# A change to a kernel

A Trainium2 kernel in Tile. Each change is traced through the code before it is run; then its result is given, and at the end why.

## The inputs

From the reference program:

~~~python
kernel_name = 'mk_adaln_ffn_d2_seqx_r4_dd6d52'
~~~

The reference program's inputs, by name, type and shape:

~~~text
x: float32 [128, 64, 1024]
cond_128: float32 [128, 128]
fside_S_0: float32 [64]
L0_cond_W0: float32 [128, 128]
L0_cond_b0: float32 [128]
L0_cond_W1: float32 [128, 128]
L0_cond_b1: float32 [128]
L0_cond_W2: float32 [128, 8]
L0_cond_b2: float32 [8]
L0_cond_weight: float32 [8, 64, 64, 1]
L0_cond_bias_k: float32 [8, 64]
L0_ffn_A: float32 [1024, 128]
L0_ffn_B: float32 [1024, 128]
L0_ffn_bias: float32 [1024]
L1_cond_weight: float32 [64, 16, 9]
L1_cond_c_weight: float32 [64, 128]
L1_ffn_W_up: float32 [1024, 1024]
L1_ffn_gate_w: float32 [4, 1024]
L1_ffn_expert_bias: float32 [4]
L1_ffn_lora_A: float32 [4, 8, 1024]
L1_ffn_lora_B: float32 [4, 1024, 8]
~~~

## The kernel

This version passes the check below.

~~~python
from contextlib import ExitStack
import numpy as np
import concourse.bass as bass
import concourse.tile as tile
from concourse import mybir
from concourse.masks import make_identity
from concourse._compat import with_exitstack
F32 = mybir.dt.float32
AF = mybir.ActivationFunctionType
ALU = mybir.AluOpType
AX = mybir.AxisListType
PSUM = bass.MemoryType.PSUM
P = 128
NB, CH, L = 128, 64, 1024
NPAIR = NB // 2
GP = 2
NG = NPAIR // GP
NC = L // P
Q = 8
GC = 16
NGC = CH // GC
BG = 2 * NGC
PAD = 4
E, R = 4, 8
ER = E * R
GL = E + ER
COLS = ((0, 340), (340, 342), (682, 342))
NX = 3
NBD = 3
FIRST = 4
PK = tuple(np.cumsum([0, P, P, 1, 1, P, 8, 8, CH, CH, E]).tolist())
@with_exitstack
def block(ctx: ExitStack, tc: tile.TileContext, a: dict, out: bass.AP):
    nc = tc.nc
    const = ctx.enter_context(tc.tile_pool(name="const", bufs=1))
    xpool = ctx.enter_context(tc.tile_pool(name="xpool", bufs=7))
    xtp = ctx.enter_context(tc.tile_pool(name="xtp", bufs=4))
    ps = ctx.enter_context(tc.tile_pool(name="ps", bufs=4, space=PSUM))
    psb = ctx.enter_context(tc.tile_pool(name="psb", bufs=1, space=PSUM))
    ps1 = ctx.enter_context(tc.tile_pool(name="ps1", bufs=1, space=PSUM))
    xbp = ctx.enter_context(tc.tile_pool(name="xbp", bufs=2))
    x1d = ctx.enter_context(tc.tile_pool(name="x1d", bufs=NX, space=bass.MemoryType.DRAM))
    bcp = ctx.enter_context(tc.tile_pool(name="bcp", bufs=3))
    z0p = ctx.enter_context(tc.tile_pool(name="z0p", bufs=2))
    cvp = ctx.enter_context(tc.tile_pool(name="cvp", bufs=1))
    ytp = ctx.enter_context(tc.tile_pool(name="ytp", bufs=2))
    sp = ctx.enter_context(tc.tile_pool(name="sp", bufs=2))
    dram = ctx.enter_context(tc.tile_pool(name="dram", bufs=1, space=bass.MemoryType.DRAM))
    ET = mybir.EngineType
    ctx.enter_context(tc.manual_schedule(engines={ET.PE, ET.Pool, ET.SP, ET.Activation, ET.DVE}))
    def bank(name):
        return ps.tile([P, 512], F32, tag="bank", name=name)
    def loaded(name, shape, src=None, pool=const, eng=nc.sync):
        t = pool.tile(shape, F32, tag=name, name=name)
        eng.dma_start(t, a[name] if src is None else src)
        return t
    ident = const.tile([P, P], F32, name="ident")
    make_identity(nc, ident)
    xs, xts, bds, bcs = {}, {}, {}, {}
    def load_x(pr, eng=nc.gpsimd):
        xts[pr] = xtp.tile([P, NC, P], F32, tag="xt", name=f"xt{pr}")
        xs[pr] = xpool.tile([P, L], F32, tag="x", name=f"x{pr}")
        eng.dma_start(xts[pr], a["xt"][pr])
        eng.dma_start(xs[pr], a["x"][pr])
    BD = []
    for i in range(NBD):
        t = const.tile([P, GP, 2, CH], F32, name=f"bd{i}")
        nc.vector.memset(t, 0.0)
        BD.append(t)
    pk = const.tile([P, PK[-1]], F32, name="pk")
    nc.sync.dma_start(pk[:, : PK[4]], a["pk"][:, : PK[4]])
    nc.sync.dma_start(pk[:, PK[4] :], a["pk"][:, PK[4] :])
    condT, w0, b0, b1, w1, w2, b2, cwT, fs, ebias = (pk[:, f:t] for f, t in zip(PK, PK[1:]))
    warm = const.tile([P, 1], F32, name="warm")
    nc.vector.memset(warm, 0.0)
    nc.scalar.activation(warm, warm, AF.Gelu)
    bk = loaded("bias_k", [8, CH])
    bt = loaded("B", [P, NC, P])
    load_x(0, nc.sync)
    at = loaded("AT", [P, L])
    wk = loaded("wk", [P, 8, 2, CH], eng=nc.scalar)
    fbias = loaded("ffn_bias", [P, L], a["ffn_bias"].unsqueeze(0).partition_broadcast(P), eng=nc.scalar)
    wups = []
    def load_wup(k, eng):
        first, n = COLS[k]
        cols = slice(first + GL if k else 0, first + GL + n)
        wups.append(const.tile([P, NC, cols.stop - cols.start], F32, name=f"wup{k}"))
        eng.dma_start(wups[k], a["wup"][:, :, cols])
    X = []
    for i in range(NX):
        t = cvp.tile([P, BG, P + 1], F32, tag=f"X{i}", name=f"X{i}")
        nc.gpsimd.memset(t[0 : P // 2, :, 0:1], 0.0)
        nc.gpsimd.memset(t[P // 2 : P, :, P : P + 1], 0.0)
        X.append(t)
    att = const.tile([P, 4, 32], F32, name="att")
    nc.gpsimd.memset(att, 0.0)
    ones = const.tile([P, P], F32, name="ones")
    nc.gpsimd.memset(ones, 1.0)
    rank = const.tile([P, E], F32, name="rank")
    for e in range(E):
        nc.gpsimd.memset(rank[:, e : e + 1], float(E - e))
    sel = const.tile([P, FIRST, CH, 2], F32, name="sel")
    nc.vector.tensor_copy(
        sel,
        ident[:, : 2 * FIRST].rearrange("p (t b) -> p t b", b=2).unsqueeze(2).to_broadcast([P, FIRST, CH, 2]),
    )
    aggd = dram.tile([NB, CH, CH], F32, name="aggd")
    smalld = dram.tile([NB, 2, CH], F32, name="smalld")
    def load_cond(g):
        if g * GP >= FIRST:
            bds[g] = BD[g % NBD]
            for b in range(2):
                nc.sync.dma_start(
                    bds[g].rearrange("(r two) t b o -> two r t b o", two=2)[b, :, :, b, :],
                    aggd.rearrange("(t two) r o -> two r t o", two=2)[b, :, g * GP : (g + 1) * GP],
                )
        bcs[g] = bcp.tile([P, GP, 2, 2, CH], F32, tag="bc", name=f"bc{g}")
        nc.sync.dma_start(
            bcs[g].rearrange("p t b k o -> p (t b k o)"),
            smalld[2 * g * GP : 2 * (g + 1) * GP]
            .rearrange("b k o -> (b k o)")
            .unsqueeze(0)
            .partition_broadcast(P),
        )
    def mlp(w, h, b, name):
        p = bank(f"p{name}")
        nc.tensor.matmul(p[:, :NB], w, h, start=True, stop=True)
        o = const.tile([P, NB], F32, tag=name, name=name)
        nc.scalar.activation(o, p[:, :NB], AF.Gelu, bias=b)
        return o
    def condition():
        h = mlp(w1, mlp(w0, condT, b0, "h0"), b1, "h1")
        p = bank("plogit")
        nc.tensor.matmul(p[:, :8], h, w2, start=True, stop=True)
        lg = const.tile([P, 8], F32, name="lg0")
        nc.vector.tensor_tensor(lg, p[:, :8], b2, ALU.add)
        nmx = const.tile([P, 1], F32, name="nmx")
        nc.vector.tensor_reduce(nmx, lg, AX.X, ALU.max, negate=True)
        ex = const.tile([P, 8], F32, name="ex")
        nc.scalar.activation(ex, lg, AF.Exp, bias=nmx)
        sm = const.tile([P, 1], F32, name="sm")
        nc.vector.tensor_reduce(sm, ex, AX.X, ALU.add)
        rs = const.tile([P, 1], F32, name="rs")
        nc.vector.reciprocal(rs, sm)
        nc.vector.tensor_scalar(att[:, :, :8], ex.unsqueeze(1).to_broadcast([P, 4, 8]), rs, None, ALU.mult)
    def turn_att():
        p = bank("pattT")
        nc.tensor.transpose(p[:, :P], att.rearrange("p j k -> p (j k)"), ident)
        nc.scalar.copy(attT, p[:, :P])
    bred = const.tile([P, P], F32, name="bred")
    def b_sums():
        p = bank("pbsum")
        nc.tensor.matmul(p[:8, :P], ones[:, :8], bred, start=True, stop=True)
        nc.tensor.matmul(p[:, P : P + 1], bred, ones[:, :1], start=True, stop=True)
        nc.scalar.copy(bs8, p[:8, :P])
        nc.scalar.copy(bsum, p[:, P : P + 1])
    attx, bdx, mv = {}, {}, {}
    def own_att(pr):
        p = bank(f"pattx{pr}")
        nc.tensor.matmul(p[:, :8], sel[:, pr].rearrange("p o b -> p (o b)"), att[:, 0, :8], start=True, stop=True)
        attx[pr] = const.tile([P, 8], F32, name=f"attx{pr}")
        nc.vector.tensor_copy(attx[pr], p[:, :8])
    def own_bias(pr):
        mv[pr] = const.tile([8, 2, CH], F32, name=f"mv{pr}")
        for b in range(2):
            nc.scalar.activation(mv[pr][:, b], bk, AF.Copy, scale=attT[:8, 2 * pr + b : 2 * pr + b + 1])
    def own_bd(pr):
        bdx[pr] = const.tile([P, 2, CH], F32, name=f"bdx{pr}")
        for k in range(8):
            w = attx[pr][:, k : k + 1]
            if k == 0:
                nc.vector.tensor_scalar(bdx[pr], wk[:, k], w, None, ALU.mult)
            else:
                nc.vector.scalar_tensor_tensor(bdx[pr], wk[:, k], w, bdx[pr], ALU.mult, ALU.add)
    bs8 = const.tile([8, P], F32, name="bs8")
    attT = const.tile([P, NB], F32, name="attT")
    bsum = const.tile([P, 1], F32, name="bsum")
    def condition_rest():
        p = bank("psmall")
        nc.tensor.matmul(p[:, :CH], attT[:8, :], bk, start=True, stop=True)
        nc.tensor.matmul(p[:, CH : 2 * CH], condT, cwT, start=True, stop=True)
        small = const.tile([NB, 2, CH], F32, name="small")
        nc.scalar.copy(small[:, 0], p[:, :CH])
        nc.vector.tensor_tensor(small[:, 1], p[:, CH : 2 * CH], fs, ALU.add)
        return small
    def agg_all():
        agg = const.tile([NB, 4, 2, 512], F32, name="agg")
        for h in range(2):
            ps4 = [bank(f"pagg{h}_{j}") for j in range(4)]
            for j in range(4):
                rows = slice(32 * j, 32 * (j + 1))
                nc.tensor.matmul(ps4[j], attT[rows, :], wa[rows, h], start=True, stop=True)
            for j in range(4):
                if j % 2:
                    nc.scalar.copy(agg[:, j, h], ps4[j])
                else:
                    nc.vector.tensor_copy(agg[:, j, h], ps4[j])
        nc.sync.dma_start(aggd.rearrange("b i o -> b (i o)"), agg.rearrange("b j h n -> b (j h n)"))
    xbs, z0s, yts, opened = {}, {}, {}, {}
    def layer0_in(pr):
        xt = xts.pop(pr)
        pxb = bank(f"pxb{pr}")
        for c in range(NC):
            nc.tensor.matmul(pxb[:, :P], xt[:, c, :], bt[:, c, :], start=(c == 0), stop=(c == NC - 1))
        xb = xbp.tile([P, P], F32, tag="xb", name=f"xb{pr}")
        nc.scalar.copy(xb, pxb[:, :P])
        xbs[pr] = xb
    def layer0_mix(pr):
        g, t = pr // GP, pr % GP
        own = pr < FIRST
        pz = bank(f"pz{pr}")
        bd = bdx[pr] if own else bds[g][:, t]
        nc.tensor.matmul(pz[:, :P], xbs.pop(pr), bd.rearrange("p b o -> p (b o)"), start=True, stop=not own)
        z0 = z0p.tile([P, P], F32, tag="z0", name=f"z0_{pr}")
        to = z0.rearrange("k (o b) -> k b o", b=2)
        pzv = pz[:, :P].rearrange("k (b o) -> k b o", b=2)
        if own:
            nc.tensor.matmul(pz[:, :P], bs8, mv[pr].rearrange("k b o -> k (b o)"), start=False, stop=True)
            nc.scalar.copy(to, pzv)
        else:
            nc.vector.scalar_tensor_tensor(to, bcs[g][:, t, :, 0, :], bsum, pzv, ALU.mult, ALU.add)
        z0s[pr] = z0
    def layer0_out(pr, cond=None):
        x, z0 = xs[pr], z0s.pop(pr)
        xt = X[pr % NX]
        d = x1d.tile([Q, P, P], F32, tag="x1d", name=f"x1d{pr}")
        dv = d.rearrange("q (c g) m -> (q c) g m", g=BG)
        h = P // 2
        for hf in range(2):
            cols = slice(hf * 512, (hf + 1) * 512)
            qs = slice(hf * Q // 2, (hf + 1) * Q // 2)
            pd = bank(f"pd{pr}_{hf}")
            nc.tensor.matmul(pd, z0, at[:, cols], start=True, stop=True)
            nc.vector.tensor_tensor(x[:, cols], pd, x[:, cols], ALU.add)
            nc.sync.dma_start(
                d[qs].rearrange("q r m -> r q m"), x[:, cols].rearrange("r (q m) -> r q m", m=P)
            )
        if cond is not None:
            nc.sync.dma_start(smalld, cond)
        nc.sync.dma_start(xt[h:, :, :P], dv[:h])
        nc.sync.dma_start(xt[:h, :, 1 : P + 1], dv[h:])
    def conv(pr, batches=(0, 1)):
        xt = X[pr % NX]
        if 0 in batches:
            yts[pr] = ytp.tile([P, Q, P], F32, tag="yt", name=f"yt{pr}")
        yt = yts[pr]
        for b in batches:
            pc = bank(f"pc{pr}_{b}")
            for g in range(NGC):
                for s in range(2):
                    nc.tensor.matmul(
                        pc[:, g * P : (g + 1) * P],
                        xt[:, 2 * g + b, s : s + P],
                        ws[:, g, s, :],
                        start=(s == 0),
                        stop=(s == 1),
                    )
            nc.vector.tensor_tensor(
                yt.rearrange("m q (o g two) -> m two g q o", two=2, g=NGC)[:, b],
                pc.rearrange("m (g q o) -> m g q o", g=NGC, q=Q),
                bcs[pr // GP][:, pr % GP, b, 1, :]
                .rearrange("m (g o) -> m g o", g=NGC)
                .unsqueeze(2)
                .to_broadcast([P, NGC, Q, GC]),
                ALU.add,
            )
    def ffn_bank(pr, k):
        x, yt = xs[pr], yts[pr]
        first, n = COLS[k]
        of = GL if k == 0 else 0
        if k == 0:
            opened[pr] = [
                psb.tile([P, 512], F32, tag="base0", name=f"pb0_{pr}"),
                psb.tile([P, 2, 512], F32, tag="base", name=f"pb{pr}"),
            ]
        pb = opened[pr][0] if k == 0 else opened[pr][1][:, k - 1]
        for c in range(NC):
            nc.tensor.matmul(
                pb[:, : of + n], yt[:, c, :], wups[k][:, c], start=(c == 0), stop=(c == NC - 1 and k == 0)
            )
        if k:
            return
        lg = sp.tile([P, E], F32, tag="lg", name=f"lg{pr}")
        nc.vector.tensor_tensor(lg, pb[:, :E], ebias, ALU.add)
        mx = sp.tile([P, 1], F32, tag="mx", name=f"mx{pr}")
        nc.vector.tensor_reduce(mx, lg, AX.X, ALU.max)
        sc = sp.tile([P, E], F32, tag="sc", name=f"sc{pr}")
        nc.vector.scalar_tensor_tensor(sc, lg, mx, rank, ALU.is_equal, ALU.mult)
        ms = sp.tile([P, 1], F32, tag="ms", name=f"ms{pr}")
        nc.vector.tensor_reduce(ms, sc, AX.X, ALU.max)
        oh = sp.tile([P, E], F32, tag="oh", name=f"oh{pr}")
        nc.vector.tensor_scalar(oh, sc, ms, None, ALU.is_equal)
        zm = sp.tile([P, 3, E, R], F32, tag="zm", name=f"zm{pr}")
        for j in range(3):
            nc.vector.tensor_tensor(
                zm[:, j],
                pb[:, E:GL].rearrange("p (e r) -> p e r", e=E),
                oh.unsqueeze(2).to_broadcast([P, E, R]),
                ALU.mult,
            )
        nc.vector.tensor_tensor(x[:, :n], pb[:, GL : GL + n], x[:, :n], ALU.add)
        opened[pr].append(zm)
    def ffn_turn(pr):
        zm = opened[pr].pop()
        pzt = ps1.tile([3 * ER, P], F32, tag="zt", name=f"pzt{pr}")
        nc.tensor.transpose(pzt, zm.rearrange("p k e r -> p (k e r)"), ident)
        zt = sp.tile([3 * ER, P], F32, tag="zts", name=f"zt{pr}")
        nc.scalar.copy(zt, pzt)
        opened[pr].append(zt)
    def ffn_out(pr):
        x = xs.pop(pr)
        _, pb, zt = opened.pop(pr)
        del yts[pr]
        pl = bank(f"pl{pr}")
        for k, (first, n) in enumerate(COLS):
            rows = slice(k * ER, (k + 1) * ER)
            to = pb[:, k - 1, :n] if k else pl[:, :n]
            nc.tensor.matmul(to, zt[rows, :], lb[rows, :n], start=(k == 0), stop=True)
        n = COLS[0][1]
        nc.vector.tensor_tensor(x[:, :n], pl[:, :n], x[:, :n], ALU.add)
        xv = x[:, n:].rearrange("p (k c) -> p k c", k=2)
        nc.vector.tensor_tensor(xv, pb[:, :, : COLS[1][1]], xv, ALU.add)
        nc.sync.dma_start(out[pr], x)
    def add_fbias(pr, eng):
        eng.tensor_tensor(xs[pr], xs[pr], fbias, ALU.add)
    condition()
    nc.vector.tensor_reduce(bred, bt.rearrange("p c k -> p k c"), AX.X, ALU.add)
    ws = loaded("ws", [P, NGC, 2, P], eng=nc.scalar)
    own_att(0)
    turn_att()
    own_bias(0)
    layer0_in(0)
    b_sums()
    own_bd(0)
    add_fbias(0, nc.vector)
    layer0_mix(0)
    load_wup(0, nc.scalar)
    small = condition_rest()
    layer0_out(0, small)
    load_cond(0)
    load_wup(1, nc.sync)
    load_x(1, nc.sync)
    load_wup(2, nc.sync)
    lb = loaded("lb", [3 * ER, COLS[1][1]])
    for pr in range(1, FIRST):
        own_att(pr)
        own_bias(pr)
        own_bd(pr)
    add_fbias(1, nc.gpsimd)
    load_x(2)
    load_x(3)
    wa = loaded("wa", [P, 2, 512], eng=nc.gpsimd)
    conv(0)
    for pr in range(NPAIR):
        ahead, more = pr + 2, pr + 1 < NPAIR
        if pr + 4 < NPAIR:
            load_x(pr + 4)
        if pr % GP == 0 and pr + GP < NPAIR and pr:
            load_cond(pr // GP + 1)
        if ahead < NPAIR:
            add_fbias(ahead, nc.gpsimd)
        ffn_bank(pr, 0)
        if pr == 0:
            layer0_in(1)
            layer0_mix(1)
            layer0_out(1)
            load_cond(1)
        ffn_bank(pr, 1)
        ffn_turn(pr)
        ffn_bank(pr, 2)
        ffn_out(pr)
        if pr == 1:
            agg_all()
        if ahead < NPAIR:
            layer0_in(ahead)
        if more:
            conv(pr + 1, (0,))
        if ahead < NPAIR:
            layer0_mix(ahead)
        if more:
            conv(pr + 1, (1,))
        if ahead < NPAIR:
            layer0_out(ahead)
def _by_rows(v):
    v = v.reshape(2, NGC, GC, *v.shape[2:])
    return np.moveaxis(v, (2, 1, 0), (0, 1, 2)).reshape(P, *v.shape[3:])
def _by_channel(w, axis):
    return np.take(w, np.arange(CH).reshape(NGC, GC).T.ravel(), axis)
def _phased(w):
    return w.reshape(*w.shape[:-1], P, Q).swapaxes(-1, -2).reshape(w.shape)
def _rows(w):
    n = w.shape[0]
    return _phased(w).T.reshape(Q, P, n).transpose(1, 0, 2)
def _banks(w):
    n = COLS[1][1]
    return np.concatenate([np.pad(w[:, f : f + k], ((0, 0), (0, n - k))) for f, k in COLS])
def _taps(w):
    ws = np.zeros((Q, GC, NGC, 2, Q, GC), w.dtype)
    for g in range(NGC):
        own = w[g * GC : (g + 1) * GC]
        for s in range(2):
            for p in range(Q):
                for q in range(Q):
                    k = Q * s + p - q
                    if 0 <= k < w.shape[2]:
                        ws[p, :, g, s, q, :] = own[:, :, k].T
    return ws.reshape(P, NGC, 2, P)
def kernel(**inputs):
    import concourse.bacc as bacc
    from concourse.bass_utils import run_bass_kernel_spmd
    i = {k: np.asarray(v) for k, v in inputs.items()}
    x = _phased(np.stack([_by_rows(i["x"][2 * t : 2 * t + 2]) for t in range(NPAIR)]))
    w = _by_channel(_by_channel(i["L0_cond_weight"][..., 0], 1), 2).transpose(2, 0, 1)[..., None]
    lora_a = i["L1_ffn_lora_A"].reshape(ER, L)
    arrays = {
        "x": x,
        "xt": x.reshape(NPAIR, P, NC, P).transpose(0, 3, 2, 1),
        "pk": np.concatenate(
            [
                i["cond_128"].T,
                i["L0_cond_W0"],
                i["L0_cond_b0"][:, None],
                i["L0_cond_b1"][:, None],
                i["L0_cond_W1"],
                i["L0_cond_W2"],
                np.tile(i["L0_cond_b2"], (P, 1)),
                i["L1_cond_c_weight"].T,
                np.tile(i["fside_S_0"], (P, 1)),
                np.tile(i["L1_ffn_expert_bias"], (P, 1)),
            ],
            1,
        ),
        "wk": np.stack(
            [np.pad(w, ((0, 0),) * 3 + ((b, 1 - b),)) for b in range(2)], 1
        ).reshape(P, 8, CH, 2).swapaxes(2, 3),
        "wa": np.pad(
            w[..., 0].swapaxes(0, 1).reshape(8, 4, 1024).swapaxes(0, 1), ((0, 0), (0, 24), (0, 0))
        ).reshape(P, 2, 512),
        "bias_k": _by_channel(i["L0_cond_bias_k"], 1),
        "AT": _phased(i["L0_ffn_A"].T),
        "B": _rows(i["L0_ffn_B"].T),
        "ffn_bias": _phased(i["L0_ffn_bias"]),
        "ws": _taps(i["L1_cond_weight"]),
        "wup": np.concatenate(
            [_rows(np.concatenate([i["L1_ffn_gate_w"], lora_a])), _phased(_rows(i["L1_ffn_W_up"]))], -1
        ),
        "lb": _banks(_phased(i["L1_ffn_lora_B"].transpose(0, 2, 1).reshape(ER, L))),
    }
    arrays = {k: np.ascontiguousarray(v) for k, v in arrays.items()}
    nc = bacc.Bacc("TRN2", target_bir_lowering=False, num_devices=1)
    aps = {
        k: nc.dram_tensor(f"in_{k}", v.shape, mybir.dt.from_np(v.dtype), kind="ExternalInput").ap()
        for k, v in arrays.items()
    }
    out = nc.dram_tensor("out", (NPAIR, P, L), F32, kind="ExternalOutput").ap()
    with tile.TileContext(nc) as tc:
        block(tc, aps, out)
    r = run_bass_kernel_spmd(nc, [{f"in_{k}": v for k, v in arrays.items()}], core_ids=[0])
    got = r.results[0]["out"].reshape(NPAIR, GC, NGC, 2, Q, P)
    return np.ascontiguousarray(got.transpose(0, 3, 2, 1, 5, 4)).reshape(NB, CH, L)
~~~

## The check

Each version is built for the chip and then run in the instruction-level simulator with its race detector on. The run must end, and the outputs must be finite and agree with the reference within bounds. A version can fail by a data race, a semaphore race, a deadlock, NaN or inf, wrong values, a read of memory that it has not written, or a refusal by the build. The simulator fills memory that was never written with NaN and refuses most reads of bytes that still belong to an earlier tile. Tile gives a tile its slot at its first write; tiles of one tag take their slots in the order in which the code first writes them, while other ready work may be reordered; a deadlock over slots is found when the kernel is built. The race detector takes semaphore waits and drains, with what follows from them, as order. Queue order serves between TensorE's matmuls and transposes, except in the row-tile case below; on another engine it does not order a compute instruction's write after an earlier compute instruction's read, whatever the distance. It also counts as data races, when nothing orders them, two engines on one PSUM bank and 32-partition quadrant, reads included; two matmuls from different row tiles of one tiling mode into one bank and quadrant; and two Pool instructions in which different Q7 cores both read or both write the same 16 partitions, the cores being counted from each operand's start partition. A wait on an engine's compute instruction covers its earlier compute instructions. Most reads of SBUF or PSUM bytes last written under another tensor's name are refused, padding included.

## Change 1, to the kernel above

~~~diff
--- before.py
+++ after.py
@@ -24,20 +24,21 @@
 E, R = 4, 8
 ER = E * R
 GL = E + ER
-COLS = ((0, 340), (340, 342), (682, 342))
+HC = NC // 2
+N = 512
+GT = 64
 NX = 3
 NBD = 3
-FIRST = 4
+FIRST = 6
 PK = tuple(np.cumsum([0, P, P, 1, 1, P, 8, 8, CH, CH, E]).tolist())
 @with_exitstack
 def block(ctx: ExitStack, tc: tile.TileContext, a: dict, out: bass.AP):
     nc = tc.nc
     const = ctx.enter_context(tc.tile_pool(name="const", bufs=1))
-    xpool = ctx.enter_context(tc.tile_pool(name="xpool", bufs=7))
-    xtp = ctx.enter_context(tc.tile_pool(name="xtp", bufs=4))
+    xpool = ctx.enter_context(tc.tile_pool(name="xpool", bufs=8))
+    xtp = ctx.enter_context(tc.tile_pool(name="xtp", bufs=3))
     ps = ctx.enter_context(tc.tile_pool(name="ps", bufs=4, space=PSUM))
     psb = ctx.enter_context(tc.tile_pool(name="psb", bufs=1, space=PSUM))
-    ps1 = ctx.enter_context(tc.tile_pool(name="ps1", bufs=1, space=PSUM))
     xbp = ctx.enter_context(tc.tile_pool(name="xbp", bufs=2))
     x1d = ctx.enter_context(tc.tile_pool(name="x1d", bufs=NX, space=bass.MemoryType.DRAM))
     bcp = ctx.enter_context(tc.tile_pool(name="bcp", bufs=3))
@@ -45,13 +46,15 @@
     cvp = ctx.enter_context(tc.tile_pool(name="cvp", bufs=1))
     ytp = ctx.enter_context(tc.tile_pool(name="ytp", bufs=2))
     sp = ctx.enter_context(tc.tile_pool(name="sp", bufs=2))
+    sums = ctx.enter_context(tc.tile_pool(name="sums", bufs=1))
+    tmp = ctx.enter_context(tc.tile_pool(name="tmp", bufs=1))
     dram = ctx.enter_context(tc.tile_pool(name="dram", bufs=1, space=bass.MemoryType.DRAM))
     ET = mybir.EngineType
     ctx.enter_context(tc.manual_schedule(engines={ET.PE, ET.Pool, ET.SP, ET.Activation, ET.DVE}))
     def bank(name):
         return ps.tile([P, 512], F32, tag="bank", name=name)
-    def loaded(name, shape, src=None, pool=const, eng=nc.sync):
-        t = pool.tile(shape, F32, tag=name, name=name)
+    def loaded(name, shape, src=None, tag=None, eng=nc.sync):
+        t = const.tile(shape, F32, tag=tag or name, name=name)
         eng.dma_start(t, a[name] if src is None else src)
         return t
     ident = const.tile([P, P], F32, name="ident")
@@ -80,12 +83,20 @@
     at = loaded("AT", [P, L])
     wk = loaded("wk", [P, 8, 2, CH], eng=nc.scalar)
     fbias = loaded("ffn_bias", [P, L], a["ffn_bias"].unsqueeze(0).partition_broadcast(P), eng=nc.scalar)
-    wups = []
-    def load_wup(k, eng):
-        first, n = COLS[k]
-        cols = slice(first + GL if k else 0, first + GL + n)
-        wups.append(const.tile([P, NC, cols.stop - cols.start], F32, name=f"wup{k}"))
-        eng.dma_start(wups[k], a["wup"][:, :, cols])
+    W = {}
+    def load_w(name, eng):
+        pool = tmp if name == "12" else const
+        W[name] = pool.tile([P, HC, N], F32, tag="tmp" if name == "12" else f"w{name}", name=f"w{name}")
+        eng.dma_start(W[name], a[f"w{name}"])
+    def w_sums():
+        for name, x, y, op in (
+            ("T1", "12", "11", ALU.subtract),
+            ("T2", "22", "T1", ALU.subtract),
+            ("T3", "22", "12", ALU.subtract),
+            ("-T4", "21", "T2", ALU.subtract),
+        ):
+            W[name] = const.tile([P, HC, N], F32, name=f"w{name}")
+            nc.vector.tensor_tensor(W[name], W[x], W[y], op)
     X = []
     for i in range(NX):
         t = cvp.tile([P, BG, P + 1], F32, tag=f"X{i}", name=f"X{i}")
@@ -104,6 +115,8 @@
         sel,
         ident[:, : 2 * FIRST].rearrange("p (t b) -> p t b", b=2).unsqueeze(2).to_broadcast([P, FIRST, CH, 2]),
     )
+    fold = const.tile([P, GL], F32, name="fold")
+    nc.vector.tensor_tensor(fold, ident[:, :GL], ident[:, GT : GT + GL], ALU.add)
     aggd = dram.tile([NB, CH, CH], F32, name="aggd")
     smalld = dram.tile([NB, 2, CH], F32, name="smalld")
     def load_cond(g):
@@ -184,18 +197,20 @@
         nc.vector.tensor_tensor(small[:, 1], p[:, CH : 2 * CH], fs, ALU.add)
         return small
     def agg_all():
-        agg = const.tile([NB, 4, 2, 512], F32, name="agg")
         for h in range(2):
+            agg = tmp.tile([NB, 4, 512], F32, tag="tmp", name=f"agg{h}")
             ps4 = [bank(f"pagg{h}_{j}") for j in range(4)]
             for j in range(4):
                 rows = slice(32 * j, 32 * (j + 1))
                 nc.tensor.matmul(ps4[j], attT[rows, :], wa[rows, h], start=True, stop=True)
             for j in range(4):
                 if j % 2:
-                    nc.scalar.copy(agg[:, j, h], ps4[j])
+                    nc.scalar.copy(agg[:, j], ps4[j])
                 else:
-                    nc.vector.tensor_copy(agg[:, j, h], ps4[j])
-        nc.sync.dma_start(aggd.rearrange("b i o -> b (i o)"), agg.rearrange("b j h n -> b (j h n)"))
+                    nc.vector.tensor_copy(agg[:, j], ps4[j])
+            nc.sync.dma_start(
+                aggd.rearrange("b i o -> b (i o)").rearrange("b (j h n) -> h b j n", j=4, h=2)[h], agg
+            )
     xbs, z0s, yts, opened = {}, {}, {}, {}
     def layer0_in(pr):
         xt = xts.pop(pr)
@@ -241,9 +256,9 @@
         nc.sync.dma_start(xt[:h, :, 1 : P + 1], dv[h:])
     def conv(pr, batches=(0, 1)):
         xt = X[pr % NX]
-        if 0 in batches:
-            yts[pr] = ytp.tile([P, Q, P], F32, tag="yt", name=f"yt{pr}")
-        yt = yts[pr]
+        if pr % 2 == 0 and 0 in batches:
+            yts[pr // 2] = ytp.tile([P, Q, 2, P], F32, tag="yt", name=f"yt{pr // 2}")
+        yt = yts[pr // 2][:, :, pr % 2]
         for b in batches:
             pc = bank(f"pc{pr}_{b}")
             for g in range(NGC):
@@ -264,65 +279,119 @@
                 .to_broadcast([P, NGC, Q, GC]),
                 ALU.add,
             )
-    def ffn_bank(pr, k):
-        x, yt = xs[pr], yts[pr]
-        first, n = COLS[k]
-        of = GL if k == 0 else 0
-        if k == 0:
-            opened[pr] = [
-                psb.tile([P, 512], F32, tag="base0", name=f"pb0_{pr}"),
-                psb.tile([P, 2, 512], F32, tag="base", name=f"pb{pr}"),
-            ]
-        pb = opened[pr][0] if k == 0 else opened[pr][1][:, k - 1]
+    def product(to, yt, w, first=True):
+        for c in range(HC):
+            nc.tensor.matmul(
+                to, yt[:, c], w[:, c], start=first and c == 0, stop=c == HC - 1, skip_group_check=not first
+            )
+    def halves(d):
+        yt = yts[d]
+        return [[yt[:, h * HC : (h + 1) * HC, t] for h in range(2)] for t in range(2)]
+    def ffn_a(d):
+        opened[d] = [psb.tile([P, N], F32, tag=f"pb{i}", name=f"pb{i}_{d}") for i in range(4)]
+        product(opened[d][0], halves(d)[0][0], W["11"])
+        v = sums.tile([P, N], F32, tag="v", name=f"v{d}")
+        nc.scalar.copy(v, opened[d][0])
+        return v
+    def ffn_sums(d):
+        (a0, a1), (b0, b1) = halves(d)
+        s = [sums.tile([P, HC, P], F32, tag=f"s{i}", name=f"s{i}_{d}") for i in range(4)]
+        nc.gpsimd.tensor_tensor(s[0], b0, b1, ALU.add)
+        nc.gpsimd.tensor_tensor(s[1], s[0], a0, ALU.subtract)
+        nc.gpsimd.tensor_tensor(s[2], a0, b0, ALU.subtract)
+        nc.gpsimd.tensor_tensor(s[3], a1, s[1], ALU.subtract)
+        return s
+    def gate_in(d):
+        yt = yts[d]
+        pg = bank(f"pg{d}")
         for c in range(NC):
+            rows = slice(c % 2 * GT, (c % 2 + 1) * GT)
             nc.tensor.matmul(
-                pb[:, : of + n], yt[:, c, :], wups[k][:, c], start=(c == 0), stop=(c == NC - 1 and k == 0)
+                pg[rows, : 2 * P],
+                gl[:, c, :],
+                yt[:, c].rearrange("p t r -> p (t r)"),
+                start=c < 2,
+                stop=c >= NC - 2,
             )
-        if k:
-            return
-        lg = sp.tile([P, E], F32, tag="lg", name=f"lg{pr}")
-        nc.vector.tensor_tensor(lg, pb[:, :E], ebias, ALU.add)
-        mx = sp.tile([P, 1], F32, tag="mx", name=f"mx{pr}")
+        zg = sp.tile([P, 2, P], F32, tag="zg", name=f"zg{d}")
+        nc.scalar.copy(zg.rearrange("p t r -> p (t r)"), pg[:, : 2 * P])
+        return zg
+    def gate(d, zg):
+        pt = bank(f"pgt{d}")
+        for t in range(2):
+            nc.tensor.matmul(pt[:, t * GL : (t + 1) * GL], zg[:, t], fold, start=True, stop=True)
+        pv = pt[:, : 2 * GL].rearrange("p (t c) -> p t c", t=2)
+        lg = sp.tile([P, 2, E], F32, tag="lg", name=f"lg{d}")
+        nc.vector.tensor_tensor(lg, pv[:, :, :E], ebias.unsqueeze(1).to_broadcast([P, 2, E]), ALU.add)
+        mx = sp.tile([P, 2], F32, tag="mx", name=f"mx{d}")
         nc.vector.tensor_reduce(mx, lg, AX.X, ALU.max)
-        sc = sp.tile([P, E], F32, tag="sc", name=f"sc{pr}")
-        nc.vector.scalar_tensor_tensor(sc, lg, mx, rank, ALU.is_equal, ALU.mult)
-        ms = sp.tile([P, 1], F32, tag="ms", name=f"ms{pr}")
+        sc = sp.tile([P, 2, E], F32, tag="sc", name=f"sc{d}")
+        nc.vector.tensor_tensor(sc, lg, mx.unsqueeze(2).to_broadcast([P, 2, E]), ALU.is_equal)
+        nc.vector.tensor_tensor(sc, sc, rank.unsqueeze(1).to_broadcast([P, 2, E]), ALU.mult)
+        ms = sp.tile([P, 2], F32, tag="ms", name=f"ms{d}")
         nc.vector.tensor_reduce(ms, sc, AX.X, ALU.max)
-        oh = sp.tile([P, E], F32, tag="oh", name=f"oh{pr}")
-        nc.vector.tensor_scalar(oh, sc, ms, None, ALU.is_equal)
-        zm = sp.tile([P, 3, E, R], F32, tag="zm", name=f"zm{pr}")
-        for j in range(3):
+        oh = sp.tile([P, 2, E], F32, tag="oh", name=f"oh{d}")
+        nc.vector.tensor_tensor(oh, sc, ms.unsqueeze(2).to_broadcast([P, 2, E]), ALU.is_equal)
+        zm = sp.tile([P, 2, 2, E, R], F32, tag="zm", name=f"zm{d}")
+        for h in range(2):
             nc.vector.tensor_tensor(
-                zm[:, j],
-                pb[:, E:GL].rearrange("p (e r) -> p e r", e=E),
-                oh.unsqueeze(2).to_broadcast([P, E, R]),
+                zm[:, :, h],
+                pv[:, :, E:].rearrange("p t (e r) -> p t e r", e=E),
+                oh.unsqueeze(3).to_broadcast([P, 2, E, R]),
                 ALU.mult,
             )
-        nc.vector.tensor_tensor(x[:, :n], pb[:, GL : GL + n], x[:, :n], ALU.add)
-        opened[pr].append(zm)
-    def ffn_turn(pr):
-        zm = opened[pr].pop()
-        pzt = ps1.tile([3 * ER, P], F32, tag="zt", name=f"pzt{pr}")
-        nc.tensor.transpose(pzt, zm.rearrange("p k e r -> p (k e r)"), ident)
-        zt = sp.tile([3 * ER, P], F32, tag="zts", name=f"zt{pr}")
-        nc.scalar.copy(zt, pzt)
-        opened[pr].append(zt)
-    def ffn_out(pr):
-        x = xs.pop(pr)
-        _, pb, zt = opened.pop(pr)
-        del yts[pr]
-        pl = bank(f"pl{pr}")
-        for k, (first, n) in enumerate(COLS):
-            rows = slice(k * ER, (k + 1) * ER)
-            to = pb[:, k - 1, :n] if k else pl[:, :n]
-            nc.tensor.matmul(to, zt[rows, :], lb[rows, :n], start=(k == 0), stop=True)
-        n = COLS[0][1]
-        nc.vector.tensor_tensor(x[:, :n], pl[:, :n], x[:, :n], ALU.add)
-        xv = x[:, n:].rearrange("p (k c) -> p k c", k=2)
-        nc.vector.tensor_tensor(xv, pb[:, :, : COLS[1][1]], xv, ALU.add)
-        nc.sync.dma_start(out[pr], x)
+        return zm
+    def turn(d, zm):
+        p = bank(f"pzt{d}")
+        nc.tensor.transpose(p[:, :P], zm.rearrange("p t h e r -> p (t h e r)"), ident)
+        zt = sp.tile([P, P], F32, tag="zt", name=f"zt{d}")
+        nc.scalar.copy(zt, p[:, :P])
+        return zt
+    def ffn(d, v, s):
+        (a0, a1), (b0, b1) = halves(d)
+        p = opened.pop(d)
+        xa, xb = xs.pop(2 * d), xs.pop(2 * d + 1)
+        lo, hi = slice(0, N), slice(N, L)
+        zg = gate_in(d)
+        product(p[0], a1, W["21"], False)
+        product(p[1], s[1], W["T2"])
+        u2 = sums.tile([P, N], F32, tag="u2", name=f"u2_{d}")
+        nc.vector.tensor_tensor(u2, p[1], v, ALU.add)
+        zm = gate(d, zg)
+        product(p[2], s[2], W["T3"])
+        u3 = sums.tile([P, N], F32, tag="u3", name=f"u3_{d}")
+        nc.vector.tensor_tensor(u3, p[2], u2, ALU.add)
+        nc.gpsimd.tensor_tensor(xa[:, hi], xa[:, hi], u2, ALU.add)
+        nc.gpsimd.tensor_tensor(xb[:, lo], xb[:, lo], u2, ALU.add)
+        nc.gpsimd.tensor_tensor(xb[:, hi], xb[:, hi], u3, ALU.add)
+        zt = turn(d, zm)
+        product(p[3], s[0], W["T1"])
+        nc.vector.tensor_tensor(xb[:, hi], p[3], xb[:, hi], ALU.add)
+        product(p[2], b1, W["-T4"], False)
+        product(p[3], s[3], W["22"], False)
+        del yts[d]
+        last = bank(f"pl{d}")
+        for j, to in enumerate((p[0], p[3], p[2], last)):
+            rows = slice(j * ER, (j + 1) * ER)
+            nc.tensor.matmul(to, zt[rows, :], lb[rows, :], start=j == 3, stop=True, skip_group_check=j < 3)
+        for x, cols, part in ((xa, lo, p[0]), (xa, hi, p[3]), (xb, lo, p[2]), (xb, hi, last)):
+            nc.vector.tensor_tensor(x[:, cols], part, x[:, cols], ALU.add)
+            if part is p[3]:
+                nc.sync.dma_start(out[2 * d], xa)
+        nc.sync.dma_start(out[2 * d + 1], xb)
     def add_fbias(pr, eng):
         eng.tensor_tensor(xs[pr], xs[pr], fbias, ALU.add)
+    def layer0(pr, conved=None):
+        if pr < NPAIR:
+            layer0_in(pr)
+        if conved is not None:
+            conv(conved, (0,))
+        if pr < NPAIR:
+            layer0_mix(pr)
+        if conved is not None:
+            conv(conved, (1,))
+        if pr < NPAIR:
+            layer0_out(pr)
     condition()
     nc.vector.tensor_reduce(bred, bt.rearrange("p c k -> p k c"), AX.X, ALU.add)
     ws = loaded("ws", [P, NGC, 2, P], eng=nc.scalar)
@@ -334,53 +403,53 @@
     own_bd(0)
     add_fbias(0, nc.vector)
     layer0_mix(0)
-    load_wup(0, nc.scalar)
+    load_w("11", nc.scalar)
     small = condition_rest()
     layer0_out(0, small)
     load_cond(0)
-    load_wup(1, nc.sync)
     load_x(1, nc.sync)
-    load_wup(2, nc.sync)
-    lb = loaded("lb", [3 * ER, COLS[1][1]])
+    load_w("21", nc.sync)
+    load_x(2, nc.sync)
+    gl = loaded("gl", [P, NC, GT])
+    load_w("22", nc.sync)
+    load_w("12", nc.sync)
+    lb = loaded("lb", [P, N])
     for pr in range(1, FIRST):
         own_att(pr)
         own_bias(pr)
         own_bd(pr)
     add_fbias(1, nc.gpsimd)
-    load_x(2)
+    add_fbias(2, nc.gpsimd)
     load_x(3)
-    wa = loaded("wa", [P, 2, 512], eng=nc.gpsimd)
+    add_fbias(3, nc.gpsimd)
     conv(0)
-    for pr in range(NPAIR):
-        ahead, more = pr + 2, pr + 1 < NPAIR
-        if pr + 4 < NPAIR:
-            load_x(pr + 4)
-        if pr % GP == 0 and pr + GP < NPAIR and pr:
-            load_cond(pr // GP + 1)
-        if ahead < NPAIR:
-            add_fbias(ahead, nc.gpsimd)
-        ffn_bank(pr, 0)
-        if pr == 0:
-            layer0_in(1)
-            layer0_mix(1)
-            layer0_out(1)
-            load_cond(1)
-        ffn_bank(pr, 1)
-        ffn_turn(pr)
-        ffn_bank(pr, 2)
-        ffn_out(pr)
-        if pr == 1:
+    v = ffn_a(0)
+    layer0(1)
+    load_cond(1)
+    layer0(2)
+    conv(1)
+    layer0(3)
+    w_sums()
+    load_x(4)
+    load_x(5)
+    wa = loaded("wa", [P, 2, 512], tag="wk", eng=nc.gpsimd)
+    for d in range(NPAIR // 2):
+        pairs = [pr for pr in (2 * d + 4, 2 * d + 5) if pr < NPAIR]
+        if d:
+            v = ffn_a(d)
+        s = ffn_sums(d)
+        if pairs:
+            load_cond(d + 2)
+        for pr in pairs:
+            add_fbias(pr, nc.gpsimd)
+        ffn(d, v, s)
+        if d == 0:
             agg_all()
-        if ahead < NPAIR:
-            layer0_in(ahead)
-        if more:
-            conv(pr + 1, (0,))
-        if ahead < NPAIR:
-            layer0_mix(ahead)
-        if more:
-            conv(pr + 1, (1,))
-        if ahead < NPAIR:
-            layer0_out(ahead)
+        for t in range(2):
+            if 2 * d + 6 + t < NPAIR:
+                load_x(2 * d + 6 + t)
+            if 2 * d + 2 < NPAIR:
+                layer0(2 * d + 4 + t, 2 * d + 2 + t)
 def _by_rows(v):
     v = v.reshape(2, NGC, GC, *v.shape[2:])
     return np.moveaxis(v, (2, 1, 0), (0, 1, 2)).reshape(P, *v.shape[3:])
@@ -391,9 +460,6 @@
 def _rows(w):
     n = w.shape[0]
     return _phased(w).T.reshape(Q, P, n).transpose(1, 0, 2)
-def _banks(w):
-    n = COLS[1][1]
-    return np.concatenate([np.pad(w[:, f : f + k], ((0, 0), (0, n - k))) for f, k in COLS])
 def _taps(w):
     ws = np.zeros((Q, GC, NGC, 2, Q, GC), w.dtype)
     for g in range(NGC):
@@ -411,6 +477,8 @@
     i = {k: np.asarray(v) for k, v in inputs.items()}
     x = _phased(np.stack([_by_rows(i["x"][2 * t : 2 * t + 2]) for t in range(NPAIR)]))
     w = _by_channel(_by_channel(i["L0_cond_weight"][..., 0], 1), 2).transpose(2, 0, 1)[..., None]
+    wup = _phased(_rows(i["L1_ffn_W_up"]))
+    lora_b = _phased(i["L1_ffn_lora_B"].transpose(0, 2, 1).reshape(ER, L))
     lora_a = i["L1_ffn_lora_A"].reshape(ER, L)
     arrays = {
         "x": x,
@@ -441,10 +509,13 @@
         "B": _rows(i["L0_ffn_B"].T),
         "ffn_bias": _phased(i["L0_ffn_bias"]),
         "ws": _taps(i["L1_cond_weight"]),
-        "wup": np.concatenate(
-            [_rows(np.concatenate([i["L1_ffn_gate_w"], lora_a])), _phased(_rows(i["L1_ffn_W_up"]))], -1
-        ),
-        "lb": _banks(_phased(i["L1_ffn_lora_B"].transpose(0, 2, 1).reshape(ER, L))),
+        "gl": np.pad(_rows(np.concatenate([i["L1_ffn_gate_w"], lora_a])), ((0, 0), (0, 0), (0, GT - GL))),
+        **{
+            f"w{h + 1}{k + 1}": wup[:, h * HC : (h + 1) * HC, k * N : (k + 1) * N]
+            for h in range(2)
+            for k in range(2)
+        },
+        "lb": np.concatenate([lora_b[:, :N], lora_b[:, N:]] * 2),
     }
     arrays = {k: np.ascontiguousarray(v) for k, v in arrays.items()}
     nc = bacc.Bacc("TRN2", target_bir_lowering=False, num_devices=1)
~~~

### Trace

1. The diff, in order.
   - Constants: `COLS` becomes `HC=4`, `N=512`, `GT=64`; `FIRST` goes from 4 to 6.
   - Pools: xpool 8, xtp 3, `ps1` gone, new `sums` and `tmp` with one buffer each.
   - `loaded` takes a tag; `load_w` and `w_sums` replace `load_wup`; `fold` is new.
   - `agg_all` writes two halves through tag `tmp`.
   - `yt` holds two pairs.
   - The FFN becomes seven half products over banks pb0..pb3, with a separate gate path.
   - Prologue and main loop go by double pairs d = 0..31.
   - Host arrays are `gl`, `w11`..`w22` and `lb`.

2. Algebra. Per d, the wanted results are a0·W11+a1·W21, a0·W12+a1·W22, and the same for b. Sums: S1=b0+b1, S2=S1−a0, S3=a0−b0, S4=a1−S2. `w_sums` gives T1=W12−W11, T2=W22−T1, T3=W22−W12 and −T4=W21−T2.
   - p[0] = a0W11+a1W21, which is xa lo.
   - u2 = S2·T2 + v with v = a0W11; u3 = u2 + S3·T3.
   - xa hi takes u2 and p[3] = S1T1+S4W22.
   - xb lo takes u2 and p[2] = S3T3+b1(−T4).
   - xb hi takes u3 and the early value of p[3], S1T1.

   These are the Winograd forms of all four blocks. The early read `nc.vector.tensor_tensor(xb[:, hi], p[3], ...)` stands before the S4 product, so xb hi gets S1T1 alone.

3. Do the accumulations keep their bits? `product(p[0], a1, W["21"], False)` uses no start, after the ACT copy of p[0]. The Trainium skill's PSUM page says only TensorE instructions change the bits, so the copy's read leaves them alone, and this matmul, without start, does not clear them. No other group shares pb0, pb2 or pb3, so additions land on the earlier products.

4. LoRA and gate layout. `zm` is [t, h, e, r], so transposed rows 0–31 are (a, lo), 32–63 (a, hi), 64–95 (b, lo), 96–127 (b, hi). `lb` repeats lo, hi, lo, hi. Targets p[0], p[3], p[2], last match xa lo, xa hi, xb lo, xb hi.
   `gate_in` sums even chunks into rows 0–63 and odd into 64–127; `fold` has ones at k=c and k=64+c, so `pt` columns t·36..t·36+35 hold the full sum per token. `gl` is 36 columns padded to 64, so rows 36–63 and 100–127 of `pg` are written zeros, not unwritten bytes.

5. Two open groups in `pg`: c=0 and c=1 both start. Outputs are partitions 0–63 and 64–127, disjoint quadrants, and the zero region is bank by quadrant, so neither clears the other. These are column tiles, not row tiles. Closed.

6. Row tiles. The four LoRA matmuls use row tiles 0, 1, 2, 3 into four different banks. `p[0]`, `p[3]` and `p[2]` each get the same row tile at every d, and their prior writer within a d is a full 128-row product, which is another tiling mode. `last` and the `agg_all` banks come from `ps`, whose release follows a VectorE or ScalarE read. No pair of 32-row tiles meets in a bank unordered.

7. PSUM space: four tags in psb plus four `bank` slots is 8 banks; `ps1` is gone, so exactly full.

8. SBUF bytes per partition, rounded to 32.
   - const: ident 512, bd 3072, pk 2144, warm 32, bias_k 256, B/AT/wk/ffn_bias 16384, w11/w21/w22 24576, four T tiles 32768, att and ones 1024, rank 32, sel 3072, fold 160, h0/h1 1024, softmax bits 160, bred/bs8/attT 1536, bsum 32, attx 192, mv and bdx 6144, small 512, ws 4096, gl 2048, lb 2048: 101824.
   - xpool 32768, xtp 12288, xbp 1024, bcp 6144, z0p 1024, cvp 12384, ytp 16384, sp 4416, sums 14336, tmp 8192: 108960.

   The total is 210784 against about 208 KiB = 212992. It fits, about 2,000 bytes under.

9. Shared slots.
   - `wa` under tag `wk`: [2,512] is 4096 bytes, as `wk`. Its DMA waits for `own_bd(5)`, issued earlier on DVE. `layer0_mix` reads `bdx`, not `wk`.
   - `tmp`: w12 is last read by T3 in `w_sums`; agg0 is first written in `agg_all` after that. agg1 waits for agg0's DMA, issued on SP between the halves. `-> h b j n` writes j·1024+h·512, the old layout, and both halves cover all 4096 columns.

10. `FIRST` = 6: groups 0, 1 and 2 use `bdx`; group 3 is loaded by `load_cond(3)` at d=1, after `agg_all` at d=0. BD[0] serves groups 3 and 6; group 6 loads at d=4, after `layer0_mix(7)` at the end of d=1. `sel` takes ident columns 0–11, enough for six pairs. bc slots: `load_cond(d+2)` takes group d−1's slot, whose last `conv` came at the end of d−2.

11. Slot cycles with in-order queues?
    - xt, three slots: `load_x(3)` waits for `layer0_in(0)`, `load_x(4)` for `layer0_in(1)`; at d=0 `load_x(6)` waits for `layer0_in(3)` and `load_x(7)` for `layer0_in(4)`, written just before it at t=0. That PE work needs xt4, issued earlier, and is queued behind `ffn(0)`, whose Pool work is also written before `load_x(7)`, so Pool is not waiting on itself.
    - x, eight slots: x0–x7 fill at the end of d=0; `load_x(8)` at d=1 needs out[0], already issued.
    - yt, two slots: yt2 first written by `conv(4)` at d=1, after ffn(0).
    - X: `layer0(3)` writes X0 after `conv(0)`; `layer0_out(4)` writes X1 after `conv(1)`; `layer0_out(5)` writes X2 after `conv(2)`.
    - sums: s and v of d+1 follow all reads in ffn(d). No cycle appears.

12. Inside ffn: PE waits at p[1] for Pool's s[1], which needs only `conv` outputs. DVE issues u2, then the gate, u3, then xb hi; the last waits for Pool's addition of u3, which waits for earlier DVE work. PE's transpose waits for `zm`, written before u3. Consistent order throughout.

13. Last trips. At d=29 pairs are 62 and 63, `load_cond(31)`; d=30 calls `layer0(64, 62)` and `layer0(65, 63)`, which only convolve; d=31 only runs the FFN. `load_x` stops at 63 with d=28. All x tiles get the bias once, before `layer0_out`.

14. Operands. Pool touches only SBUF (s, x, u2, u3), all from partition 0, so Q7 cores keep their own partitions. Each VectorE instruction has one PSUM input at most: u2 reads p[1] and v, `zm` reads `pv` and `oh`. Bank outputs are 512 fp32 columns. Reads of yt by `ffn_a(0)` touch only t=0, written by `conv(0)`; t=1 is written by `conv(1)` before d=0.

15. Forecast: no fault was met. The riskiest access is the continued accumulation into p[3] after VectorE's partial read; it is closed by the read being written before the S4 product in program order, with Tile ordering the two engines, and by p[3] having its own bank. The thin SBUF margin and the interleaved gate groups are the remaining doubts. The version is expected to pass.

Verdict before the run: it passes the check (chance of passing: 80 in 100).

### Result

The version passed the check.

## Why change 1 passed

A near version deadlocked:

~~~text
DeadlockException: Deadlock detected!
Tile xt7_518 (needed by I-520, InstDMACopy from kernel.py::66) is waiting for a slot of tag 'xt' of pool 'xtp' (bufs=3); all of that tag's slots are held by xt4_493, xt5_497, xt6_513.
If the tiles on a line above must be live at the same time, raise bufs= for their tag or give some of them another tag.
  line 527, in kernel: with tile.TileContext(nc) as tc:
~~~

From that version to this one:

~~~diff
--- before.py
+++ after.py
@@ -442,6 +442,4 @@
             load_cond(d + 2)
         for pr in pairs:
-            if pr + 2 < NPAIR:
-                load_x(pr + 2)
             add_fbias(pr, nc.gpsimd)
         ffn(d, v, s)
@@ -449,4 +447,6 @@
             agg_all()
         for t in range(2):
+            if 2 * d + 6 + t < NPAIR:
+                load_x(2 * d + 6 + t)
             if 2 * d + 2 < NPAIR:
                 layer0(2 * d + 4 + t, 2 * d + 2 + t)
~~~

The place that could most easily break is the `xt` ring: `bufs=3`, filled by Pool DMAs from `load_x(3)` on and freed by `layer0_in` on the TensorEngine. In the passing version `load_x(2 * d + 6 + t)` stands after `ffn(d, v, s)`, one load before each `layer0`. At d=0, `load_x(6)` reuses xt3's slot, read by `layer0_in(3)` in the prologue. `load_x(7)` comes only after `layer0(4, 2)` has written the read of xt4.

The near version called `load_x(pr + 2)` for pr 4 and 5 before `ffn(0)`. Its message says xt7 waits while xt4, xt5 and xt6 hold all three slots. xt4 is freed by `layer0_in(4)`, written after `ffn(0)`. The message does not print the rest of the cycle. Likely it is this: Pool stops at xt7's DMA, ahead of `nc.gpsimd.tensor_tensor(xb[:, hi], xb[:, hi], u3, ALU.add)`. The vector addition of `p[3]` into `xb[:, hi]` waits for that, `product(p[3], s[3], W["22"], False)` waits for the vector addition, and `layer0_in(4)` is queued behind it.

The deciding rule comes from the message and the code: where `manual_schedule` fixes an engine's order, as here, a load must not wait for a slot whose release depends on work queued behind that load.

On a chip. No chip run of this version is shown, and a pass in the simulator leaves that open.

The trace in hindsight. Step 11 decided it: it names `layer0_in(4)`, "written just before it at t=0", as the release that `load_x(7)` needs. Step 12 is incomplete at "which needs only `conv` outputs": that holds for the data, but from d=1 on `s[1]` also waits for its single-buffer slot, and stands on Pool behind earlier `load_x` calls, the kind of queueing that stopped the near version. Step 14 is false where it says Pool touches only s, x, u2 and u3, all from partition 0: Pool also reads `fbias` and runs the setup memsets, and `nc.gpsimd.memset(t[P // 2 : P, :, P : P + 1], 0.0)` starts at partition 64. Change 1 leaves those memsets as they were. The recounted SBUF total, 210784 bytes with about 2,000 spare, agrees. The pass settles, for the simulator, the step 15 doubts: the SBUF margin, the interleaved gate groups and the continued `p[3]` sum.

To carry over. When a prefetch moves within a loop or its ring shrinks, count live slots at that line and check that the read freeing the next slot does not depend on instructions queued behind the waiting load on the same engine.
